# DLRM tower: row numbers generated on chip, PE warm-up matmuls, and a new split of the early chunk-1 transposes between engines

A Trainium2 kernel in raw Bass, reviewed for correctness before it was run.

## The reference

~~~python
import numpy as np
import jax
import jax.numpy as jnp
def _softmax(x, axis=-1):
    return jax.nn.softmax(x, axis=axis)
def _gelu(x):
    return jax.nn.gelu(x, approximate=True)
def _silu(x):
    return jax.nn.silu(x)
def _sigmoid(x):
    return jax.nn.sigmoid(x)
def _layernorm(x, axis=-1, eps=1e-05):
    m = jnp.mean(x, axis=axis, keepdims=True)
    v = jnp.var(x, axis=axis, keepdims=True)
    return (x - m) / jnp.sqrt(v + eps)
def _scatter_add(tgt, idx, src, axis=0):
    return tgt.at[idx].add(src)
def _segment_sum(src, seg, n):
    return jax.ops.segment_sum(src, seg, n)
kernel_name = 'mk_dlrm_tower_d1_rec_r8_636a32'
def setup_inputs(seed: int=0):
    np.random.seed(seed)
    _w = jnp.asarray
    def _rec_inputs():
        import jax
        import jax.numpy as jnp
        _tk = jax.random.key(seed)
        dense_ctx = jax.random.normal(jax.random.fold_in(_tk, 190), (512, 16), jnp.float32)
        ids = jnp.stack([jax.random.randint(jax.random.fold_in(_tk, 200 + f), (512,), 0, v, jnp.int32) for f, v in enumerate([1250, 12500, 125000, 1000, 1000, 1250, 1250, 1000, 1000, 1250, 1250, 12500, 1000, 1000, 12500, 12500, 1000, 1250, 1250, 1000, 1000, 1250, 12500, 1250, 12500, 1250, 1000])], axis=1)
        tbl_0 = 0.05 * jax.random.normal(jax.random.fold_in(_tk, 500 + 0), (1250, 128), jnp.float32)
        tbl_1 = 0.05 * jax.random.normal(jax.random.fold_in(_tk, 500 + 1), (12500, 128), jnp.float32)
        tbl_2 = 0.05 * jax.random.normal(jax.random.fold_in(_tk, 500 + 2), (125000, 128), jnp.float32)
        tbl_3 = 0.05 * jax.random.normal(jax.random.fold_in(_tk, 500 + 3), (1000, 128), jnp.float32)
        tbl_4 = 0.05 * jax.random.normal(jax.random.fold_in(_tk, 500 + 4), (1000, 128), jnp.float32)
        tbl_5 = 0.05 * jax.random.normal(jax.random.fold_in(_tk, 500 + 5), (1250, 128), jnp.float32)
        tbl_6 = 0.05 * jax.random.normal(jax.random.fold_in(_tk, 500 + 6), (1250, 128), jnp.float32)
        tbl_7 = 0.05 * jax.random.normal(jax.random.fold_in(_tk, 500 + 7), (1000, 128), jnp.float32)
        tbl_8 = 0.05 * jax.random.normal(jax.random.fold_in(_tk, 500 + 8), (1000, 128), jnp.float32)
        tbl_9 = 0.05 * jax.random.normal(jax.random.fold_in(_tk, 500 + 9), (1250, 128), jnp.float32)
        tbl_10 = 0.05 * jax.random.normal(jax.random.fold_in(_tk, 500 + 10), (1250, 128), jnp.float32)
        tbl_11 = 0.05 * jax.random.normal(jax.random.fold_in(_tk, 500 + 11), (12500, 128), jnp.float32)
        tbl_12 = 0.05 * jax.random.normal(jax.random.fold_in(_tk, 500 + 12), (1000, 128), jnp.float32)
        tbl_13 = 0.05 * jax.random.normal(jax.random.fold_in(_tk, 500 + 13), (1000, 128), jnp.float32)
        tbl_14 = 0.05 * jax.random.normal(jax.random.fold_in(_tk, 500 + 14), (12500, 128), jnp.float32)
        tbl_15 = 0.05 * jax.random.normal(jax.random.fold_in(_tk, 500 + 15), (12500, 128), jnp.float32)
        tbl_16 = 0.05 * jax.random.normal(jax.random.fold_in(_tk, 500 + 16), (1000, 128), jnp.float32)
        tbl_17 = 0.05 * jax.random.normal(jax.random.fold_in(_tk, 500 + 17), (1250, 128), jnp.float32)
        tbl_18 = 0.05 * jax.random.normal(jax.random.fold_in(_tk, 500 + 18), (1250, 128), jnp.float32)
        tbl_19 = 0.05 * jax.random.normal(jax.random.fold_in(_tk, 500 + 19), (1000, 128), jnp.float32)
        tbl_20 = 0.05 * jax.random.normal(jax.random.fold_in(_tk, 500 + 20), (1000, 128), jnp.float32)
        tbl_21 = 0.05 * jax.random.normal(jax.random.fold_in(_tk, 500 + 21), (1250, 128), jnp.float32)
        tbl_22 = 0.05 * jax.random.normal(jax.random.fold_in(_tk, 500 + 22), (12500, 128), jnp.float32)
        tbl_23 = 0.05 * jax.random.normal(jax.random.fold_in(_tk, 500 + 23), (1250, 128), jnp.float32)
        tbl_24 = 0.05 * jax.random.normal(jax.random.fold_in(_tk, 500 + 24), (12500, 128), jnp.float32)
        tbl_25 = 0.05 * jax.random.normal(jax.random.fold_in(_tk, 500 + 25), (1250, 128), jnp.float32)
        tbl_26 = 0.05 * jax.random.normal(jax.random.fold_in(_tk, 500 + 26), (1000, 128), jnp.float32)
        _rk = jax.random.fold_in(_tk, 7)
        W_top1 = 0.0521996 * jax.random.normal(jax.random.fold_in(_tk, 801), (367, 512), jnp.float32)
        W_top2 = 0.0441942 * jax.random.normal(jax.random.fold_in(_tk, 802), (512, 256), jnp.float32)
        W_top3 = 0.0625 * jax.random.normal(jax.random.fold_in(_tk, 803), (256, 1), jnp.float32)
        b_top1 = jnp.zeros((512,), jnp.float32)
        b_top2 = jnp.zeros((256,), jnp.float32)
        return (dense_ctx, ids, tbl_0, tbl_1, tbl_2, tbl_3, tbl_4, tbl_5, tbl_6, tbl_7, tbl_8, tbl_9, tbl_10, tbl_11, tbl_12, tbl_13, tbl_14, tbl_15, tbl_16, tbl_17, tbl_18, tbl_19, tbl_20, tbl_21, tbl_22, tbl_23, tbl_24, tbl_25, tbl_26, W_top1, b_top1, W_top2, b_top2, W_top3)
    dense_ctx, ids, tbl_0, tbl_1, tbl_2, tbl_3, tbl_4, tbl_5, tbl_6, tbl_7, tbl_8, tbl_9, tbl_10, tbl_11, tbl_12, tbl_13, tbl_14, tbl_15, tbl_16, tbl_17, tbl_18, tbl_19, tbl_20, tbl_21, tbl_22, tbl_23, tbl_24, tbl_25, tbl_26, W_top1, b_top1, W_top2, b_top2, W_top3 = _rec_inputs()
    def _L0_rec_setup():
        import jax, jax.numpy as jnp
        import numpy as np
        NUM_FEATURES = 27
        EMBED_DIM = 128
        BATCH = 4096
        key = jax.random.key(seed)
        inputs = jax.random.normal(key, (BATCH, NUM_FEATURES, EMBED_DIM), dtype=jnp.float32)
        return {'inputs': inputs}
    _L0_rec_all = _L0_rec_setup()
    _L0_rec_in = {k: v for k, v in _L0_rec_all.items() if k in ()}
    del _L0_rec_all
    return {'dense_ctx': dense_ctx, 'ids': ids, 'tbl_0': tbl_0, 'tbl_1': tbl_1, 'tbl_2': tbl_2, 'tbl_3': tbl_3, 'tbl_4': tbl_4, 'tbl_5': tbl_5, 'tbl_6': tbl_6, 'tbl_7': tbl_7, 'tbl_8': tbl_8, 'tbl_9': tbl_9, 'tbl_10': tbl_10, 'tbl_11': tbl_11, 'tbl_12': tbl_12, 'tbl_13': tbl_13, 'tbl_14': tbl_14, 'tbl_15': tbl_15, 'tbl_16': tbl_16, 'tbl_17': tbl_17, 'tbl_18': tbl_18, 'tbl_19': tbl_19, 'tbl_20': tbl_20, 'tbl_21': tbl_21, 'tbl_22': tbl_22, 'tbl_23': tbl_23, 'tbl_24': tbl_24, 'tbl_25': tbl_25, 'tbl_26': tbl_26, 'W_top1': W_top1, 'b_top1': b_top1, 'W_top2': W_top2, 'b_top2': b_top2, 'W_top3': W_top3}
def reference(dense_ctx, ids, tbl_0, tbl_1, tbl_2, tbl_3, tbl_4, tbl_5, tbl_6, tbl_7, tbl_8, tbl_9, tbl_10, tbl_11, tbl_12, tbl_13, tbl_14, tbl_15, tbl_16, tbl_17, tbl_18, tbl_19, tbl_20, tbl_21, tbl_22, tbl_23, tbl_24, tbl_25, tbl_26, W_top1, b_top1, W_top2, b_top2, W_top3):
    import jax
    import jax.numpy as jnp
    def _L0_rec_ref(inputs):
        import jax, jax.numpy as jnp
        import numpy as np
        NUM_FEATURES = 27
        EMBED_DIM = 128
        BATCH = 4096
        interactions = jnp.einsum('bnd,bmd->bnm', inputs, inputs)
        n = inputs.shape[1]
        i, j = jnp.triu_indices(n, k=1)
        return interactions[:, i, j]
    e = jnp.stack([tbl_0[ids[:, 0]], tbl_1[ids[:, 1]], tbl_2[ids[:, 2]], tbl_3[ids[:, 3]], tbl_4[ids[:, 4]], tbl_5[ids[:, 5]], tbl_6[ids[:, 6]], tbl_7[ids[:, 7]], tbl_8[ids[:, 8]], tbl_9[ids[:, 9]], tbl_10[ids[:, 10]], tbl_11[ids[:, 11]], tbl_12[ids[:, 12]], tbl_13[ids[:, 13]], tbl_14[ids[:, 14]], tbl_15[ids[:, 15]], tbl_16[ids[:, 16]], tbl_17[ids[:, 17]], tbl_18[ids[:, 18]], tbl_19[ids[:, 19]], tbl_20[ids[:, 20]], tbl_21[ids[:, 21]], tbl_22[ids[:, 22]], tbl_23[ids[:, 23]], tbl_24[ids[:, 24]], tbl_25[ids[:, 25]], tbl_26[ids[:, 26]]], axis=1)
    z = _L0_rec_ref(e)
    z = z.reshape(z.shape[0], -1)
    h = jnp.concatenate([z, dense_ctx], axis=1)
    h = jnp.maximum(h @ W_top1 + b_top1, 0.0)
    h = jnp.maximum(h @ W_top2 + b_top2, 0.0)
    y = h @ W_top3
    return y
_drawn_inputs = setup_inputs
def setup_inputs(seed=0):
    import zlib
    import numpy as np
    out = dict(_drawn_inputs(seed))
    spreads = {'b_top1': (0.0, 0.1), 'b_top2': (0.0, 0.1)}
    factors = {}
    for name, (base, spread) in spreads.items():
        noise = np.random.default_rng([zlib.crc32(name.encode()), seed]).standard_normal(out[name].shape)
        drawn = base * np.exp(spread * noise) if base else spread * noise
        out[name] = jnp.asarray(drawn.astype(out[name].dtype))
    for name, factor in factors.items():
        out[name] = (out[name] * factor).astype(out[name].dtype)
    return out
~~~

## The kernel before

This version passed the check below.

~~~python
from contextlib import ExitStack
import concourse.bass as bass
from concourse import mybir
F32 = mybir.dt.float32
F32R = mybir.dt.float32r
I32 = mybir.dt.int32
U32 = mybir.dt.uint32
ALU = mybir.AluOpType
ACT = mybir.ActivationFunctionType
P = 128
QUAD = 32
QUADS = P // QUAD
BANK = 512
TGROUP = 4
PICK_ROWS = 8
ROWBUFS = 3
H1_ORDER = (2, 3, 0, 1)
PICKED = (3, 4, 7, 8, 12, 13, 16, 19)
def pair_place(lower, upper):
    return (upper - 1) % QUADS, lower, (upper - 1) // QUADS
def slot_order(features):
    return list(PICKED) + [t for t in range(features) if t not in PICKED]
def dlrm_tower(nc, ids, ids_picked, row_numbers, dense, picked, gathered, w1, b1, w2, b2, w3, out):
    K = len(picked)
    F = K + len(gathered)
    CHUNKS = ids.shape[1]
    DROWS, B = dense.shape[1:]
    D = gathered[0].shape[1]
    TILES, H1 = w1.shape[1:]
    H2 = w2.shape[2]
    OB1, OB2 = H1 // P, H2 // P
    PR = row_numbers.shape[0]
    BLOCKS = P // QUADS
    REGION = 2 * (BANK // P)
    REGIONS = BLOCKS // REGION
    assert D == P and B == CHUNKS * P == BANK and F <= QUAD - DROWS and OB1 == 4 and OB2 == 2
    assert TILES == pair_place(0, F - 1)[2] + 1 and CHUNKS == ROWBUFS + 1
    GROUPS = [(a, min(a + TGROUP, F)) for a in range(K, F, TGROUP)]
    NG = len(GROUPS)
    LASTK = PICK_ROWS - 1
    HALFK = PICK_ROWS // 2
    assert K >= TILES and K > NG
    with ExitStack() as ctx:
        def sb(name, shape, dt=F32):
            return ctx.enter_context(nc.sbuf_tensor(name, shape, dt))
        def ps(name, shape):
            return ctx.enter_context(nc.psum_tensor(name, shape, F32))
        def sem(name):
            return ctx.enter_context(nc.semaphore(name))
        idx = sb("idx", [P, CHUNKS, F - K], I32)
        rows = sb("rows", [P, ROWBUFS, F - K, D])
        embT = sb("embT", [P, CHUNKS, BLOCKS, QUADS, QUAD])
        pairs = sb("pairs", [P, TILES, B])
        ident = sb("ident", [P, P])
        w1_sb = sb("w1_sb", [P, TILES, H1])
        w2_sb = sb("w2_sb", [P, OB1, H2])
        w3_sb = sb("w3_sb", [P, OB2])
        b1_sb = sb("b1_sb", [P, OB1])
        b2_sb = sb("b2_sb", [P, OB2])
        zero = sb("zero", [P, 1])
        h1 = sb("h1", [P, 2, OB1, P])
        h2 = sb("h2", [P, 2, OB2, P])
        y_sb = sb("y_sb", [1, B])
        rownum = sb("rownum", [PR, PICK_ROWS])
        wanted = sb("wanted", [PR, 2, B], I32)
        table = sb("table", [PR, 2, PICK_ROWS, D])
        high = sb("high", [PR, 2, PICK_ROWS, D], F32R)
        low = sb("low", [PR, 2, PICK_ROWS, D], F32R)
        onehot = sb("onehot", [PR, 2, PICK_ROWS, B], F32R)
        last_negated = sb("last_negated", [PR, 1])
        one = sb("one", [PR, 1])
        off = sb("off", [PR, B])
        tp = [ps(f"tp{i}", [P, TGROUP, P]) for i in range(2)]
        gram = [ps(f"gram{i}", [P, REGION, P]) for i in range(2)]
        acc = [ps(f"acc{i}", [P, BANK]) for i in range(2)]
        s_ids = sem("s_ids")
        s_w1 = sem("s_w1")
        s_small = sem("s_small")
        s_dense = sem("s_dense")
        s_y = sem("s_y")
        s_rownum = sem("s_rownum")
        s_table = [sem(f"s_table{i}") for i in range(2)]
        s_wanted = [sem(f"s_wanted{i}") for i in range(2)]
        s_gath = [[sem(f"s_gath{c}_{q}") for q in range(NG)] for c in range(CHUNKS)]
        s_zeroident = sem("s_zeroident")
        s_zero = sem("s_zero")
        s_ident = sem("s_ident")
        s_padded = sem("s_padded")
        s_cleared = sem("s_cleared")
        s_onehot = sem("s_onehot")
        s_lasthot = sem("s_lasthot")
        s_consts = sem("s_consts")
        s_negated = sem("s_negated")
        s_off = sem("s_off")
        s_high = sem("s_high")
        s_low = sem("s_low")
        s_pick = sem("s_pick")
        s_pickout = sem("s_pickout")
        s_tp = sem("s_tp")
        s_emb = [sem(f"s_emb{i}") for i in range(2)]
        s_gram = sem("s_gram")
        s_pairs = [sem(f"s_pairs_{e}") for e in ("dve", "act")]
        s_h1 = sem("s_h1")
        s_h1out = [sem(f"s_h1out{i}") for i in range(2)]
        s_h2 = sem("s_h2")
        s_h2out = [sem(f"s_h2out{i}") for i in range(2)]
        s_yacc = sem("s_yacc")
        s_yout = sem("s_yout")
        def h1_bank(o):
            return acc[o][:, 0:P] if o < 2 else gram[o - 2][:, 0, :]
        def emb_out(copy, n):
            a, b = GROUPS[n % NG]
            return copy(embT[:, n // NG, :, :, a:b].rearrange("d g s t -> d s g t"),
                        tp[n % 2][:, 0:b - a, :].rearrange("d t (s g) -> d s g t", s=QUADS))
        def pairs_out(copy, c, h, quadrants):
            for s in quadrants:
                b0 = c * P + s * BLOCKS + h * REGION
                for j in range(QUADS):
                    uppers = range(1 + j, F, QUADS)
                    at = s * (F - 1) + j
                    src = gram[h % 2][QUAD * s:QUAD * s + F, :, at:at + QUADS * (len(uppers) - 1) + 1:QUADS]
                    last = copy(pairs[QUAD * j:QUAD * j + F, 0:len(uppers), b0:b0 + REGION],
                                src.rearrange("p g r -> p r g"))
            return last
        def groups_after(c, o):
            if c + 1 == CHUNKS:
                return []
            after = {None: [0, 1], 2: [2], 3: [3], 0: [], 1: range(4, NG)}
            if c == 0:
                after = {None: [1, 2], 2: [3], 3: [], 0: [], 1: range(4, NG)}
            return [NG * (c + 1) + q for q in after[o] if q < NG]
        block = ctx.enter_context(nc.Block())
        @block.sync
        def _(sp):
            def load_picked(i):
                if i >= 2:
                    sp.wait_ge(s_onehot, (i - 1) * LASTK)
                    sp.wait_ge(s_lasthot, i - 1)
                sp.dma_start(wanted[:, i % 2, :],
                             ids_picked[i:i + 1, :].to_broadcast([PR, B])).then_inc(s_wanted[i % 2], 16)
                if i >= 2:
                    sp.wait_ge(s_low, i - 1)
                rows_of = picked[i].rearrange("(p k) d -> p k d", k=PICK_ROWS)
                cut = PR // 16 * 16
                for a, b in ((0, cut), (cut, PR)):
                    sp.dma_start(table[a:b, i % 2, :, :], rows_of[a:b]).then_inc(s_table[i % 2], 16)
            sp.dma_start(idx[:, :, :], ids).then_inc(s_ids, 16)
            load_picked(0)
            load_picked(1)
            sp.dma_start(w2_sb[:, :, :], w2).then_inc(s_small, 16)
            sp.dma_start(w3_sb[:, :], w3).then_inc(s_small, 16)
            sp.dma_start(b1_sb[:, :], b1).then_inc(s_small, 16)
            sp.dma_start(b2_sb[:, :], b2).then_inc(s_small, 16)
            for i in range(2, K):
                load_picked(i)
            sp.dma_start(w1_sb[:, :, :], w1).then_inc(s_w1, 16)
            sp.wait_ge(s_cleared, 1)
            for j in range(QUADS):
                top = QUAD * (j + 1)
                sp.dma_start(pairs[top - DROWS:top, 0, :], dense[j]).then_inc(s_dense, 16)
            for c in range(CHUNKS):
                sp.wait_ge(s_yout, c + 1)
                sp.dma_start(out[c], y_sb[0:1, c * P:(c + 1) * P]).then_inc(s_y, 16)
            sp.wait_ge(s_y, 16 * CHUNKS)
        @block.gpsimd
        def _(pool):
            nc.gpsimd.memset(ident[:, :], 0.0).then_inc(s_zeroident, 1)
            pool.wait_ge(s_zeroident, 1)
            nc.gpsimd.affine_select(out=ident[:, :], in_=ident[:, :], compare_op=ALU.not_equal, fill=1.0,
                                    base=0, pattern=[[-1, P]], channel_multiplier=1).then_inc(s_ident, 1)
            pool.wait_ge(s_ids, 16)
            for c in range(CHUNKS):
                if c == ROWBUFS:
                    pool.wait_ge(s_tp, NG)
                for q, (a, b) in enumerate(GROUPS):
                    for t in range(a - K, b - K):
                        pool.indirect_dma_start(
                            rows[:, c % ROWBUFS, t, :], None, gathered[t],
                            bass.IndirectOffsetOnAxis(ap=idx[:, c, t:t + 1].bitcast(U32), axis=0),
                        ).then_inc(s_gath[c][q], 16)
        @block.tensor
        def _(pe):
            def pick(i):
                pe.wait_ge(s_high, i + 1)
                if i >= 2:
                    pe.wait_ge(s_pickout, i - 1)
                for k in range(HALFK):
                    pe.wait_ge(s_onehot, i * LASTK + k + 1)
                    nc.tensor.matmul(acc[i % 2][:, :], high[:, i % 2, k, :], onehot[:, i % 2, k, :],
                                     start=(k == 0), stop=False)
                pe.wait_ge(s_low, i + 1)
                for k in range(HALFK):
                    nc.tensor.matmul(acc[i % 2][:, :], low[:, i % 2, k, :], onehot[:, i % 2, k, :],
                                     start=False, stop=False)
                for k in (LASTK, *range(HALFK, LASTK)):
                    if k == LASTK:
                        pe.wait_ge(s_lasthot, i + 1)
                    else:
                        pe.wait_ge(s_onehot, i * LASTK + k + 1)
                    for part in (high, low):
                        last = nc.tensor.matmul(acc[i % 2][:, :], part[:, i % 2, k, :], onehot[:, i % 2, k, :],
                                                start=False, stop=(k == LASTK - 1 and part is low))
                last.then_inc(s_pick, 1)
            def transposes(n):
                c, q = n // NG, n % NG
                a, b = GROUPS[q]
                pe.wait_ge(s_gath[c][q], 16 * (b - a))
                if n >= 2:
                    pe.wait_ge(s_emb[n % 2], n // 2)
                for t in range(a, b):
                    last = nc.tensor.transpose(tp[n % 2][:, t - a, :], rows[:, c % ROWBUFS, t - K, :], ident[:, :])
                last.then_inc(s_tp, 1)
            def gram_region(c, h):
                n = c * REGIONS + h
                if h < 2 and c > 0:
                    pe.wait_ge(s_h1out[h], 2 * c - 1)
                if n >= 2:
                    for e in range(2):
                        pe.wait_ge(s_pairs[e], n - 1)
                for i in range(REGION):
                    four = embT[:, c, h * REGION + i, :, :]
                    last = nc.tensor.matmul(
                        gram[h % 2][:, i, 0:QUADS * (F - 1)].rearrange("p (s n) -> p s n", s=QUADS),
                        four.rearrange("d s n -> d (s n)"), four[:, :, 1:F], start=True, stop=True)
                last.then_inc(s_gram, 1)
            def layer1(c, o):
                for r in range(TILES):
                    last = nc.tensor.matmul(h1_bank(o), w1_sb[:, r, o * P:(o + 1) * P],
                                            pairs[:, r, c * P:(c + 1) * P], start=(r == 0), stop=(r == TILES - 1))
                last.then_inc(s_h1, 1)
            def layer2(c, o):
                if o == 0:
                    pe.wait_ge(s_h1out[0], 2 * c + 2)
                for n, i in enumerate(H1_ORDER):
                    if n % 2 == 1 and o == 0:
                        pe.wait_ge(s_h1out[1], 2 * c + n // 2 + 1)
                    last = nc.tensor.matmul(acc[o][:, 0:P], w2_sb[:, i, o * P:(o + 1) * P],
                                            h1[:, c % 2, i, :], start=(n == 0), stop=(n == OB1 - 1))
                last.then_inc(s_h2, 1)
            def layer3(c):
                for i in range(OB2):
                    pe.wait_ge(s_h2out[i], c + 1)
                    last = nc.tensor.matmul(acc[0][0:1, 0:P], w3_sb[:, i:i + 1], h2[:, c % 2, i, :],
                                            start=(i == 0), stop=(i == OB2 - 1))
                last.then_inc(s_yacc, 1)
            for i in range(K):
                pick(i)
                if i == 0:
                    pe.wait_ge(s_ident, 1)
                if i <= NG:
                    transposes(i)
            pe.wait_ge(s_padded, 1)
            pe.wait_ge(s_pickout, K)
            for c in range(CHUNKS):
                if c > 0:
                    layer2(c - 1, 0)
                for bank in range(2):
                    pe.wait_ge(s_emb[bank], (NG * (c + 1) + 1 - bank) // 2)
                for h in range(REGIONS):
                    gram_region(c, h)
                for n in groups_after(c, None):
                    transposes(n)
                if c > 0:
                    layer2(c - 1, 1)
                if c == 0:
                    pe.wait_ge(s_w1, 16)
                    pe.wait_ge(s_small, 64)
                    pe.wait_ge(s_dense, 16 * QUADS)
                for e in range(2):
                    pe.wait_ge(s_pairs[e], REGIONS * (c + 1))
                for o in H1_ORDER:
                    if o == 0 and c > 0:
                        pe.wait_ge(s_yout, c)
                    layer1(c, o)
                    for n in groups_after(c, o):
                        transposes(n)
                    if o == 2 and c > 0:
                        layer3(c - 1)
            for o in range(OB2):
                layer2(CHUNKS - 1, o)
            layer3(CHUNKS - 1)
        @block.vector
        def _(dve):
            def transposed(n):
                if n % 2 == 0 and n > NG:
                    dve.wait_ge(s_tp, n + 1)
                    emb_out(nc.vector.tensor_copy, n).then_inc(s_emb[0], 1)
            def h1_block(c, o):
                dve.wait_ge(s_h1, c * OB1 + H1_ORDER.index(o) + 1)
                nc.vector.tensor_scalar(h1[:, c % 2, o, :], h1_bank(o), b1_sb[:, o:o + 1], 0.0,
                                        ALU.add, ALU.max).then_inc(s_h1out[0], 1)
            def h2_block(c):
                dve.wait_ge(s_h2, c * OB2 + 1)
                nc.vector.tensor_scalar(h2[:, c % 2, 0, :], acc[0][:, 0:P], b2_sb[:, 0:1], 0.0,
                                        ALU.add, ALU.max).then_inc(s_h2out[0], 1)
            def y_row(c):
                dve.wait_ge(s_yacc, c + 1)
                nc.vector.tensor_copy(y_sb[0:1, c * P:(c + 1) * P], acc[0][0:1, 0:P]).then_inc(s_yout, 1)
            nc.vector.memset(zero[:, :], 0.0).then_inc(s_zero, 1)
            nc.vector.memset(one[:, :], 1.0).then_inc(s_consts, 1)
            dve.wait_ge(s_rownum, 16)
            for i in range(K):
                dve.wait_ge(s_wanted[i % 2], 16 * (i // 2 + 1))
                if i >= 2:
                    dve.wait_ge(s_pick, i - 1)
                for k in range(LASTK):
                    if k == HALFK:
                        dve.wait_ge(s_high, i + 1)
                        nc.vector.tensor_tensor(low[:, i % 2], table[:, i % 2], high[:, i % 2].bitcast(F32),
                                                ALU.subtract).then_inc(s_low, 1)
                    nc.vector.tensor_scalar(onehot[:, i % 2, k, :], wanted[:, i % 2, :], rownum[:, k:k + 1],
                                            None, ALU.is_equal).then_inc(s_onehot, 1)
            dve.wait_ge(s_cleared, TILES)
            dve.wait_ge(s_small, 64)
            for c in range(CHUNKS):
                if c > 0:
                    h2_block(c - 1)
                for h in range(REGIONS):
                    dve.wait_ge(s_gram, c * REGIONS + h + 1)
                    pairs_out(nc.vector.tensor_copy, c, h, (0, 1)).then_inc(s_pairs[0], 1)
                for n in groups_after(c, None):
                    transposed(n)
                for o in H1_ORDER:
                    if o % 2 == 0:
                        h1_block(c, o)
                    for n in groups_after(c, o):
                        transposed(n)
                    if o == 2 and c > 0:
                        y_row(c - 1)
            h2_block(CHUNKS - 1)
            y_row(CHUNKS - 1)
        @block.scalar
        def _(act):
            def transposed(n):
                if n % 2 == 1 or n <= NG:
                    act.wait_ge(s_tp, n + 1)
                    emb_out(nc.scalar.copy, n).then_inc(s_emb[n % 2], 1)
            def h1_block(c, o):
                act.wait_ge(s_h1, c * OB1 + H1_ORDER.index(o) + 1)
                nc.scalar.activation(h1[:, c % 2, o, :], h1_bank(o), ACT.Relu,
                                     bias=b1_sb[:, o:o + 1]).then_inc(s_h1out[1], 1)
            def h2_block(c):
                act.wait_ge(s_h2, c * OB2 + 2)
                nc.scalar.activation(h2[:, c % 2, 1, :], acc[1][:, 0:P], ACT.Relu,
                                     bias=b2_sb[:, 1:2]).then_inc(s_h2out[1], 1)
            def split(i):
                act.wait_ge(s_table[i % 2], 32 * (i // 2 + 1))
                if i >= 2:
                    act.wait_ge(s_pick, i - 1)
                nc.scalar.copy(high[:, i % 2], table[:, i % 2]).then_inc(s_high, 1)
            def last_onehot(i):
                act.wait_ge(s_wanted[i % 2], 16 * (i // 2 + 1))
                if i >= 1:
                    act.wait_ge(s_lasthot, i)
                if i >= 2:
                    act.wait_ge(s_pick, i - 1)
                nc.scalar.activation(off[:, :], wanted[:, i % 2, :], ACT.Abs,
                                     bias=last_negated[:, :]).then_inc(s_off, 1)
                act.wait_ge(s_off, i + 1)
                nc.scalar.activation(onehot[:, i % 2, LASTK, :], off[:, :], ACT.Relu,
                                     bias=one[:, :], scale=-1.0).then_inc(s_lasthot, 1)
            act.dma_start(rownum[:, :], row_numbers).then_inc(s_rownum, 16)
            act.wait_ge(s_zero, 1)
            pads = embT[:, :, :, :, F:QUAD].rearrange("d c g s n -> d (c g s) n")
            nc.scalar.copy(pads, zero[:, :].unsqueeze(2).to_broadcast(list(pads.shape))).then_inc(s_padded, 1)
            act.wait_ge(s_rownum, 16)
            nc.scalar.mul(last_negated[:, :], rownum[:, LASTK:PICK_ROWS], -1.0).then_inc(s_negated, 1)
            act.wait_ge(s_negated, 1)
            act.wait_ge(s_consts, 1)
            split(0)
            last_onehot(0)
            split(1)
            last_onehot(1)
            for i in range(K):
                if i < TILES:
                    nc.scalar.copy(pairs[:, i, :], zero[:, :].to_broadcast([P, B])).then_inc(s_cleared, 1)
                act.wait_ge(s_pick, i + 1)
                if i + 2 < K:
                    split(i + 2)
                nc.scalar.copy(embT[:, :, :, :, i].rearrange("d c g s -> d c s g"),
                               acc[i % 2][:, :].rearrange("d (c s g) -> d c s g", c=CHUNKS, s=QUADS),
                               ).then_inc(s_pickout, 1)
                if i + 2 < K:
                    last_onehot(i + 2)
                if i <= NG:
                    transposed(i)
            act.wait_ge(s_cleared, TILES)
            act.wait_ge(s_small, 64)
            for c in range(CHUNKS):
                for h in range(REGIONS):
                    act.wait_ge(s_gram, c * REGIONS + h + 1)
                    pairs_out(nc.scalar.copy, c, h, (2, 3)).then_inc(s_pairs[1], 1)
                for n in groups_after(c, None):
                    transposed(n)
                if c > 0:
                    h2_block(c - 1)
                for o in H1_ORDER:
                    if o % 2 == 1:
                        h1_block(c, o)
                    for n in groups_after(c, o):
                        transposed(n)
            h2_block(CHUNKS - 1)
def kernel(**inputs):
    import numpy as np
    import concourse.bacc as bacc
    from concourse.bass_utils import run_bass_kernel_spmd
    ids, dense, w1 = inputs["ids"], inputs["dense_ctx"], inputs["W_top1"]
    B, F = ids.shape
    h1 = w1.shape[1]
    drows = dense.shape[1] // QUADS
    order = slot_order(F)
    slot_of = {t: n for n, t in enumerate(order)}
    tiles = pair_place(0, F - 1)[2] + 1
    placed = np.zeros((QUADS, QUAD, tiles, h1), w1.dtype)
    pair = 0
    for t in range(F):
        for u in range(t + 1, F):
            lower, upper = sorted((slot_of[t], slot_of[u]))
            placed[pair_place(lower, upper)] = w1[pair]
            pair += 1
    placed[:, QUAD - drows:, 0] = w1[pair:].reshape(QUADS, drows, h1)
    K = len(PICKED)
    picked_rows = inputs[f"tbl_{PICKED[0]}"].shape[0]
    laid = {
        "ids": ids[:, order[K:]].reshape(B // P, P, F - K).transpose(1, 0, 2),
        "ids_picked": ids[:, order[:K]].T,
        "row_numbers": np.arange(picked_rows, dtype=np.float32).reshape(-1, PICK_ROWS),
        "dense": dense.T.reshape(QUADS, drows, B),
        "w1": placed.reshape(P, tiles, h1),
        "b1": inputs["b_top1"].reshape(-1, P).T,
        "w2": inputs["W_top2"].reshape(h1 // P, P, -1).transpose(1, 0, 2),
        "b2": inputs["b_top2"].reshape(-1, P).T,
        "w3": inputs["W_top3"].reshape(-1, P).T,
    }
    for t in range(F):
        laid[f"tbl_{t}"] = inputs[f"tbl_{t}"]
    nc = bacc.Bacc("TRN2", target_bir_lowering=False, num_devices=1)
    arrays, ap = {}, {}
    for name, a in laid.items():
        a = np.ascontiguousarray(a)
        arrays[f"in_{name}_dram"] = a
        ap[name] = nc.dram_tensor(f"in_{name}_dram", a.shape, mybir.dt.from_np(a.dtype), kind="ExternalInput").ap()
    out = nc.dram_tensor("out_y_dram", (B // P, 1, P), F32, kind="ExternalOutput").ap()
    tables = [ap[f"tbl_{t}"] for t in order]
    dlrm_tower(nc, ap["ids"], ap["ids_picked"], ap["row_numbers"], ap["dense"], tables[:K], tables[K:],
               ap["w1"], ap["b1"], ap["w2"], ap["b2"], ap["w3"], out)
    r = run_bass_kernel_spmd(nc, [arrays], core_ids=[0])
    return r.results[0]["out_y_dram"].reshape(B, 1)
~~~

## The change

The version removes the `row_numbers` input and its DMA by generating `rownum` and `last_negated` with two GpSimd iotas. It keeps the PE array busy before the first pick with `WARMUP` identity matmuls into `acc[1]`. It takes the first chunk-1 transpose group out of the pick loop and issues groups `NG` and `NG + 1` just after it. The vector engine, idle at that point, evacuates both, so the scalar engine can go straight on to the Gram work.

~~~diff
--- before.py
+++ after.py
@@ -13,24 +13,25 @@
 BANK = 512
 TGROUP = 4
 PICK_ROWS = 8
 ROWBUFS = 3
+WARMUP = 12
 H1_ORDER = (2, 3, 0, 1)
 PICKED = (3, 4, 7, 8, 12, 13, 16, 19)
 def pair_place(lower, upper):
     return (upper - 1) % QUADS, lower, (upper - 1) // QUADS
 def slot_order(features):
     return list(PICKED) + [t for t in range(features) if t not in PICKED]
-def dlrm_tower(nc, ids, ids_picked, row_numbers, dense, picked, gathered, w1, b1, w2, b2, w3, out):
+def dlrm_tower(nc, ids, ids_picked, dense, picked, gathered, w1, b1, w2, b2, w3, out):
     K = len(picked)
     F = K + len(gathered)
     CHUNKS = ids.shape[1]
     DROWS, B = dense.shape[1:]
     D = gathered[0].shape[1]
     TILES, H1 = w1.shape[1:]
     H2 = w2.shape[2]
     OB1, OB2 = H1 // P, H2 // P
-    PR = row_numbers.shape[0]
+    PR = picked[0].shape[0] // PICK_ROWS
     BLOCKS = P // QUADS
     REGION = 2 * (BANK // P)
     REGIONS = BLOCKS // REGION
     assert D == P and B == CHUNKS * P == BANK and F <= QUAD - DROWS and OB1 == 4 and OB2 == 2
@@ -38,9 +39,9 @@
     GROUPS = [(a, min(a + TGROUP, F)) for a in range(K, F, TGROUP)]
     NG = len(GROUPS)
     LASTK = PICK_ROWS - 1
     HALFK = PICK_ROWS // 2
-    assert K >= TILES and K > NG
+    assert K >= TILES and K >= NG and NG % 2 == 1
     with ExitStack() as ctx:
         def sb(name, shape, dt=F32):
             return ctx.enter_context(nc.sbuf_tensor(name, shape, dt))
         def ps(name, shape):
@@ -126,9 +127,9 @@
             if c + 1 == CHUNKS:
                 return []
             after = {None: [0, 1], 2: [2], 3: [3], 0: [], 1: range(4, NG)}
             if c == 0:
-                after = {None: [1, 2], 2: [3], 3: [], 0: [], 1: range(4, NG)}
+                after = {None: [2, 3], 2: [], 3: [], 0: [], 1: range(4, NG)}
             return [NG * (c + 1) + q for q in after[o] if q < NG]
         block = ctx.enter_context(nc.Block())
         @block.sync
         def _(sp):
@@ -163,8 +164,12 @@
                 sp.dma_start(out[c], y_sb[0:1, c * P:(c + 1) * P]).then_inc(s_y, 16)
             sp.wait_ge(s_y, 16 * CHUNKS)
         @block.gpsimd
         def _(pool):
+            nc.gpsimd.iota(rownum[:, :], base=0, pattern=[[1, PICK_ROWS]], channel_multiplier=PICK_ROWS,
+                           allow_small_or_imprecise_dtypes=True).then_inc(s_rownum, 1)
+            nc.gpsimd.iota(last_negated[:, :], base=-LASTK, pattern=[[0, 1]], channel_multiplier=-PICK_ROWS,
+                           allow_small_or_imprecise_dtypes=True).then_inc(s_negated, 1)
             nc.gpsimd.memset(ident[:, :], 0.0).then_inc(s_zeroident, 1)
             pool.wait_ge(s_zeroident, 1)
             nc.gpsimd.affine_select(out=ident[:, :], in_=ident[:, :], compare_op=ALU.not_equal, fill=1.0,
                                     base=0, pattern=[[-1, P]], channel_multiplier=1).then_inc(s_ident, 1)
@@ -242,14 +247,17 @@
                     pe.wait_ge(s_h2out[i], c + 1)
                     last = nc.tensor.matmul(acc[0][0:1, 0:P], w3_sb[:, i:i + 1], h2[:, c % 2, i, :],
                                             start=(i == 0), stop=(i == OB2 - 1))
                 last.then_inc(s_yacc, 1)
+            pe.wait_ge(s_ident, 1)
+            for _ in range(WARMUP):
+                nc.tensor.matmul(acc[1][:, 0:P], ident[:, :], ident[:, :], start=True, stop=True)
             for i in range(K):
                 pick(i)
-                if i == 0:
-                    pe.wait_ge(s_ident, 1)
-                if i <= NG:
+                if i < NG:
                     transposes(i)
+            transposes(NG)
+            transposes(NG + 1)
             pe.wait_ge(s_padded, 1)
             pe.wait_ge(s_pickout, K)
             for c in range(CHUNKS):
                 if c > 0:
@@ -281,9 +289,9 @@
             layer3(CHUNKS - 1)
         @block.vector
         def _(dve):
             def transposed(n):
-                if n % 2 == 0 and n > NG:
+                if n == NG or (n % 2 == 0 and n > NG):
                     dve.wait_ge(s_tp, n + 1)
                     emb_out(nc.vector.tensor_copy, n).then_inc(s_emb[0], 1)
             def h1_block(c, o):
                 dve.wait_ge(s_h1, c * OB1 + H1_ORDER.index(o) + 1)
@@ -297,9 +305,9 @@
                 dve.wait_ge(s_yacc, c + 1)
                 nc.vector.tensor_copy(y_sb[0:1, c * P:(c + 1) * P], acc[0][0:1, 0:P]).then_inc(s_yout, 1)
             nc.vector.memset(zero[:, :], 0.0).then_inc(s_zero, 1)
             nc.vector.memset(one[:, :], 1.0).then_inc(s_consts, 1)
-            dve.wait_ge(s_rownum, 16)
+            dve.wait_ge(s_rownum, 1)
             for i in range(K):
                 dve.wait_ge(s_wanted[i % 2], 16 * (i // 2 + 1))
                 if i >= 2:
                     dve.wait_ge(s_pick, i - 1)
@@ -309,8 +317,10 @@
                         nc.vector.tensor_tensor(low[:, i % 2], table[:, i % 2], high[:, i % 2].bitcast(F32),
                                                 ALU.subtract).then_inc(s_low, 1)
                     nc.vector.tensor_scalar(onehot[:, i % 2, k, :], wanted[:, i % 2, :], rownum[:, k:k + 1],
                                             None, ALU.is_equal).then_inc(s_onehot, 1)
+            transposed(NG)
+            transposed(NG + 1)
             dve.wait_ge(s_cleared, TILES)
             dve.wait_ge(s_small, 64)
             for c in range(CHUNKS):
                 if c > 0:
@@ -331,9 +341,9 @@
             y_row(CHUNKS - 1)
         @block.scalar
         def _(act):
             def transposed(n):
-                if n % 2 == 1 or n <= NG:
+                if n < NG or (n % 2 == 1 and n > NG):
                     act.wait_ge(s_tp, n + 1)
                     emb_out(nc.scalar.copy, n).then_inc(s_emb[n % 2], 1)
             def h1_block(c, o):
                 act.wait_ge(s_h1, c * OB1 + H1_ORDER.index(o) + 1)
@@ -358,14 +368,11 @@
                                      bias=last_negated[:, :]).then_inc(s_off, 1)
                 act.wait_ge(s_off, i + 1)
                 nc.scalar.activation(onehot[:, i % 2, LASTK, :], off[:, :], ACT.Relu,
                                      bias=one[:, :], scale=-1.0).then_inc(s_lasthot, 1)
-            act.dma_start(rownum[:, :], row_numbers).then_inc(s_rownum, 16)
             act.wait_ge(s_zero, 1)
             pads = embT[:, :, :, :, F:QUAD].rearrange("d c g s n -> d (c g s) n")
             nc.scalar.copy(pads, zero[:, :].unsqueeze(2).to_broadcast(list(pads.shape))).then_inc(s_padded, 1)
-            act.wait_ge(s_rownum, 16)
-            nc.scalar.mul(last_negated[:, :], rownum[:, LASTK:PICK_ROWS], -1.0).then_inc(s_negated, 1)
             act.wait_ge(s_negated, 1)
             act.wait_ge(s_consts, 1)
             split(0)
             last_onehot(0)
@@ -381,9 +388,9 @@
                                acc[i % 2][:, :].rearrange("d (c s g) -> d c s g", c=CHUNKS, s=QUADS),
                                ).then_inc(s_pickout, 1)
                 if i + 2 < K:
                     last_onehot(i + 2)
-                if i <= NG:
+                if i < NG:
                     transposed(i)
             act.wait_ge(s_cleared, TILES)
             act.wait_ge(s_small, 64)
             for c in range(CHUNKS):
@@ -419,13 +426,11 @@
             placed[pair_place(lower, upper)] = w1[pair]
             pair += 1
     placed[:, QUAD - drows:, 0] = w1[pair:].reshape(QUADS, drows, h1)
     K = len(PICKED)
-    picked_rows = inputs[f"tbl_{PICKED[0]}"].shape[0]
     laid = {
         "ids": ids[:, order[K:]].reshape(B // P, P, F - K).transpose(1, 0, 2),
         "ids_picked": ids[:, order[:K]].T,
-        "row_numbers": np.arange(picked_rows, dtype=np.float32).reshape(-1, PICK_ROWS),
         "dense": dense.T.reshape(QUADS, drows, B),
         "w1": placed.reshape(P, tiles, h1),
         "b1": inputs["b_top1"].reshape(-1, P).T,
         "w2": inputs["W_top2"].reshape(h1 // P, P, -1).transpose(1, 0, 2),
@@ -441,8 +446,8 @@
         arrays[f"in_{name}_dram"] = a
         ap[name] = nc.dram_tensor(f"in_{name}_dram", a.shape, mybir.dt.from_np(a.dtype), kind="ExternalInput").ap()
     out = nc.dram_tensor("out_y_dram", (B // P, 1, P), F32, kind="ExternalOutput").ap()
     tables = [ap[f"tbl_{t}"] for t in order]
-    dlrm_tower(nc, ap["ids"], ap["ids_picked"], ap["row_numbers"], ap["dense"], tables[:K], tables[K:],
+    dlrm_tower(nc, ap["ids"], ap["ids_picked"], ap["dense"], tables[:K], tables[K:],
                ap["w1"], ap["b1"], ap["w2"], ap["b2"], ap["w3"], out)
     r = run_bass_kernel_spmd(nc, [arrays], core_ids=[0])
     return r.results[0]["out_y_dram"].reshape(B, 1)
~~~

## The check

The check is the build for the chip, then a run in the instruction-level simulator with its race detector on. The run must end, and the outputs must be finite and agree with the reference within bounds. The ways it can end:

A. it passes
B. a data race: two accesses to the same memory (SBUF, PSUM or DRAM) that nothing orders, a PSUM bank conflict among them
C. a semaphore race: a wait that different increments can meet, or an increment or clear that is not ordered with a wait and can change what the wait sees
D. deadlock or hang: instructions wait on each other for ever, whether the build finds the cycle, the simulator stops, or the run times out
E. NaN or inf turns up in an output or on the way
F. wrong values: finite, but they differ from the reference by more than the check allows
G. a read of memory that was never written or still holds another tile's data, or an access out of bounds
H. the build refuses the kernel: no space, an operand or instruction that the hardware rules do not allow, or a check of the builder such as low-precision accumulation
I. the chip stops the program with an error

## The review, before the run

Constants: F = 27, K = 8, GROUPS start at 8, 12, 16, 20, 24, so NG = 5. CHUNKS = 4, REGIONS = 4, TILES = 7, PR = 125. The new assert holds: 8 >= 7, 8 >= 5, and 5 is odd.

**Transpose schedule on PE.** The pick loop issues n = 0..4, then come `transposes(NG)` and `transposes(NG + 1)`, n = 5 and 6. `groups_after(0, ...)` gives n = 7 and 8 after the Gram and n = 9 after o = 1. Chunk 1 is covered exactly once.

**Who evacuates.** ACT takes n = 0..4, 7, 9, 11 and so on. DVE takes n = 5, 6, 8, 10 and so on. Each n has one owner, and every owner calls it.

**Semaphore parity, the least trusted place.** PE guards a `tp` bank with `pe.wait_ge(s_emb[n % 2], n // 2)`, which assumes that evacuation n increments `s_emb[n % 2]`. ACT does so. DVE has the fixed `emb_out(nc.vector.tensor_copy, n).then_inc(s_emb[0], 1)`. That was right while DVE only handled even n. The condition `if n == NG or (...)` now admits n = 5, which reads `tp[1]` but increments `s_emb[0]`.

Counts:
- `s_emb[0]`: n = 0, 2, 4 from ACT, then n = 5 and 6 from DVE, giving 5.
- `s_emb[1]`: n = 1, 3 from ACT, giving 2.
- `transposes(5)` needs `s_emb[1]` >= 2: met.
- `transposes(6)` needs `s_emb[0]` >= 3: met.
- Chunk 0's Gram needs 3 and 2: met.
- `transposes(7)` needs `s_emb[1]` >= 3: the value is 2.

The next increment of `s_emb[1]` is ACT's n = 7, behind `act.wait_ge(s_tp, n + 1)`, that is `s_tp` >= 8, which only `transposes(7)` supplies. PE and ACT wait on each other. DVE stops at n = 8 on `s_tp` >= 9, and SP stops on `s_yout`. No timing avoids this. Chunk 1's Gram would also need `s_emb[1]` >= 5, one more than this scheme could give it.

**Could the misplaced increment show as a race first?** The risk is n = 5 counting as the third increment of `s_emb[0]` and releasing `tp[0]` before ACT has read n = 4. ACT issues `transposed(4)` in trip 4 and `split(7)` in trip 5. PE's `pick(7)` waits for `s_high` >= 8 before `transposes(5)`, and DVE waits for `s_tp` >= 6. So the n = 4 increment always precedes the n = 5 one, and the wait for 3 is met by 0, 2, 4 alone. A stricter semaphore checker could still object to DVE's increment running beside PE's wait.

**Other buffers, found safe.**
- `embT`: DVE writes chunk 1, slots 8..15, while ACT may still be writing slot 7. The bytes are disjoint.
- PSUM: DVE reads `tp[1]` while PE writes `tp[0]`; these are separate banks.
- Warm-up: PE waits for `s_ident`. `acc[1]` has no reader until `pick(1)` restarts it with `start=(k == 0)` on the same engine.
- `rownum`: iota gives 8p + k, exact in fp32. DVE waits for `s_rownum` >= 1, matching the new increment.
- `last_negated`: -7 - 8p, equal to the old negated column. ACT waits for `s_negated`.
- Gathers: chunk 3 reuses buffer 0 after `s_tp` >= 5, which n = 0..4 supply inside the pick loop.
- Pick loop: the `s_high`, `s_low`, `s_onehot`, `s_lasthot` and `s_pickout` counts are unchanged.
- Host: `row_numbers` is removed from the arrays, the signature and the call together.

**Build.** Both iotas write small SBUF fp32 tiles from GpSimd and pass the imprecise-dtype flag. The warm-up matmul is fp32, 128 by 128, within one bank. Neither looks refusable.

Chances: A 1, B 2, C 5, D 89, E 0.5, F 0.5, G 0.5, H 1, I 0.5.

Forecast: D

## The result

The version deadlocked.

~~~text
DeadlockException: Deadlock detected!
simulate(): machine quiescent with 37 timeline(s) still parked — deadlock:
  core 0 I-106: parked on SemWait { wait: SyncWait { sync_type: semaphore, id: 157, ant_name: Some("s_yout"), wait_mode: sem_ge_imm, wait_value: Some(1), wait_reg: None }, receive_overhead_ns: 0 }
  core 0 I-1188: parked on SemWait { wait: SyncWait { sync_type: semaphore, id: 144, ant_name: Some("s_tp"), wait_mode: sem_ge_imm, wait_value: Some(9), wait_reg: None }, receive_overhead_ns: 7 }
  core 0 I-1190: parked on DeviceAcquire { device: Engine { engine: DVE, component: WAIT_STAGE }, role: OTHER, parts: DeviceParts { mask: 65535, mode: 0 } }
  core 0 I-1192: parked on DeviceAcquire { device: Engine { engine: DVE, component: WAIT_STAGE }, role: OTHER, parts: DeviceParts { mask: 65535, mode: 0 } }
  core 0 I-1194: parked on DeviceAcquire { device: Engine { engine: DVE, component: WAIT_STAGE }, role: OTHER, parts: DeviceParts { mask: 65535, mode: 0 } }
  core 0 I-1196: parked on DeviceAcquire { device: Engine { engine: DVE, component: WAIT_STAGE }, role: OTHER, parts: DeviceParts { mask: 65535, mode: 0 } }
  core 0 I-1197: parked on DeviceAcquire { device: Engine { engine: DVE, component: WAIT_STAGE }, role: OTHER, parts: DeviceParts { mask: 65535, mode: 0 } }
  core 0 I-1198: parked on DeviceAcquire { device: Engine { engine: DVE, component: WAIT_STAGE }, role: OTHER, parts: DeviceParts { mask: 65535, mode: 0 } }
  core 0 I-1199: parked on DeviceAcquire { device: Engine { engine: DVE, component: WAIT_STAGE }, role: OTHER, parts: DeviceParts { mask: 65535, mode: 0 } }
  core 0 I-1200: parked on DeviceAcquire { device: Engine { engine: DVE, component: WAIT_STAGE }, role: OTHER, parts: DeviceParts { mask: 65535, mode: 0 } }
  core 0 I-1205: parked on DeviceAcquire { device: Engine { engine: DVE, component: ISSUE_QUEUE }, role: OTHER, parts: DeviceParts { mask: 65535, mode: 0 } }
  core 0 I-1484: parked on SemWait { wait: SyncWait { sync_type: semaphore, id: 144, ant_name: Some("s_tp"), wait_mode: sem_ge_imm, wait_value: Some(8), wait_reg: None }, receive_overhead_ns: 8 }
  core 0 I-1486: parked on DeviceAcquire { device: Engine { engine: Activation, component: WAIT_STAGE }, role: OTHER, parts: DeviceParts { mask: 65535, mode: 0 } }
  core 0 I-1488: parked on DeviceAcquire { device: Engine { engine: Activation, component: WAIT_STAGE }, role: OTHER, parts: DeviceParts { mask: 65535, mode: 0 } }
  core 0 I-1490: parked on DeviceAcquire { device: Engine { engine: Activation, compo
~~~

## The repair

A later version passed the same check. Against the failing version:

~~~diff
--- before.py
+++ after.py
@@ -292,7 +292,7 @@
             def transposed(n):
                 if n == NG or (n % 2 == 0 and n > NG):
                     dve.wait_ge(s_tp, n + 1)
-                    emb_out(nc.vector.tensor_copy, n).then_inc(s_emb[0], 1)
+                    emb_out(nc.vector.tensor_copy, n).then_inc(s_emb[n % 2], 1)
             def h1_block(c, o):
                 dve.wait_ge(s_h1, c * OB1 + H1_ORDER.index(o) + 1)
                 nc.vector.tensor_scalar(h1[:, c % 2, o, :], h1_bank(o), b1_sb[:, o:o + 1], 0.0,
~~~

## Why

**The fault.** The change widened DVE's condition in `transposed` to `if n == NG or (n % 2 == 0 and n > NG):`. The line under it stayed as `emb_out(nc.vector.tensor_copy, n).then_inc(s_emb[0], 1)`. The hard-coded bank 0 was right while DVE handled only even n. With NG = 5, DVE now also evacuates n = 5, which reads `tp[1]` but is counted on `s_emb[0]`.

**The counts.** PE guards each `tp` bank with `pe.wait_ge(s_emb[n % 2], n // 2)`.
- `s_emb[0]` receives n = 0, 2, 4 from ACT and n = 5, 6 from DVE, so 5.
- `s_emb[1]` receives only n = 1 and 3 from ACT, so 2.
- `transposes(5)` needs `s_emb[1]` >= 2, and `transposes(6)` needs `s_emb[0]` >= 3. Both pass.
- Chunk 0's Gram needs 3 and 2. It passes too.
- `transposes(7)` needs `s_emb[1]` >= 3, and the value is 2.

**Code order.**
- PE issues `transposes(NG)`, `transposes(NG + 1)`, the four Gram regions of chunk 0, and then `transposes(7)` from `groups_after(0, None)`.
- ACT copies its quadrants of those four regions and then reaches `transposed(7)`.
- DVE evacuates n = 5 and 6, copies its quadrants, skips n = 7 and reaches `transposed(8)`.
- SP has passed its loads and stands at the first output store.

**Who waits for whom.** PE, at `transposes(7)`, waits for a third increment of `s_emb[1]`. The next one in any program is ACT's n = 7. ACT stands just before it at `act.wait_ge(s_tp, n + 1)`, which needs 8. `s_tp` is 7 after n = 0..6, and the eighth increment comes from `transposes(7)` itself. DVE and SP wait downstream of this cycle.

**The tool message.** The wait on `s_tp` with value 9 can only be DVE's n = 8: ACT skips even n above NG, and Pool waits for 5. The wait with value 8 can only be ACT's n = 7. The wait on `s_yout` with value 1 is SP's first store: PE's own wait for 1 comes in chunk 1, after `transposes(7)`. The entries parked on the DVE and Activation `WAIT_STAGE` and the DVE `ISSUE_QUEUE` are instructions queued behind the blocked ones.

**The repair.** It changes one expression, to `s_emb[n % 2]`. Now n = 5 raises `s_emb[1]` to 3 and `transposes(7)` can go. `s_emb[0]` counts 0, 2, 4, 6, so `transposes(8)` finds its 4, and chunk 1's Gram finds 5 on each bank. This is a cure: each semaphore again counts the copies out of its own bank. It also removes an over-count. Under the faulty code n = 0, 2, 4, 5 are enough for the count of 4 that `transposes(8)` waits for, so that wait no longer stands for n = 6. In this code n = 6 is ordered first all the same: PE's Gram regions 2 and 3 wait on `s_pairs[0]`, which DVE raises only after its n = 6 copy. The hang stops PE before `transposes(8)` in any case.

**Not involved.** The two iotas, the removed `row_numbers` input, the `WARMUP` matmuls, the ACT condition and the new `groups_after` entries are untouched by the repair, and the repaired version passes with them.

**Not settled.** The printed message is cut off, and the part shown has no line for PE. PE's park on `s_emb[1]` follows from the code and from the two `s_tp` values; it is not read from the tool.

## On a chip

The fault would hang a chip as well. By the code, no engine can supply the third increment of `s_emb[1]` under any timing, and the Trainium skill's "Debugging Trainium Hangs" names unsatisfiable semaphore waits as a cause of kernel hangs, which end in a timeout. No chip run is shown.

## The review in hindsight

The review chose D and named the line and the cycle. The deciding step was "The condition `if n == NG or (...)` now admits n = 5, which reads `tp[1]` but increments `s_emb[0]`." It then counted both semaphores against PE's waits from `transposes(5)` on until one failed, at `transposes(7)`.

It also predicted where the other engines would stand: ACT on `s_tp` >= 8, DVE on `s_tp` >= 9 and SP on `s_yout`. All three appear in the tool message, the two `s_tp` waits with those values.

It rightly separated the hang from a possible race by showing that the n = 4 copy precedes the n = 5 one. One gap remains in that part. It tested the early release of `tp[0]` only at `transposes(6)`. At `transposes(8)` the count of 4 would be met by n = 0, 2, 4 and 5, without n = 6. There PE's earlier waits on `s_pairs[0]` already put DVE's n = 6 copy first, and the hang comes before it, so the forecast is not affected.

## What to carry to other kernels

When work moves from one engine to another, check that the semaphore it increments is still chosen by the buffer it frees. A constant index that was right for one parity becomes wrong as soon as a condition admits the other. Tally each per-bank semaphore by listing the work items that raise it, and compare the tally with every wait in order. Early waits may pass: here the misplaced count blocked nothing until that bank's next use, two groups later.
